# A change to a kernel

A Trainium2 kernel in raw Bass for eight cores. Each change is traced through the code before it is run; then its result is given, and at the end why.

## The inputs

From the reference program:

~~~python
kernel_name = 'mk_seq_preln_d1_jaxref_1024_4ea94b'
def setup_inputs(seed: int = 0):
    np.random.seed(seed)
    _w = jnp.asarray
    def _L0_attn_setup():
        import jax, jax.numpy as jnp
        import numpy as np
        B, T, D = (2, 2048, 1024)
        H = 16
        HD = D // H
        DL = 512
        NR = 64
        EPS = 1.1920929e-07
        def _rms_norm(x, w):
            ms = jnp.mean(jnp.square(x), axis=-1, keepdims=True)
            return x * jax.lax.rsqrt(ms + EPS) * w
        key = jax.random.key(seed)
        ks = jax.random.split(key, 10)
        s = 0.02
        return {'x': jax.random.normal(ks[0], (B, T, D), dtype=jnp.float32), 'W_DQ': jax.random.normal(ks[1], (DL, HD), dtype=jnp.float32) * s, 'W_UQ': jax.random.normal(ks[2], (HD, DL), dtype=jnp.float32) * s, 'W_DKV': jax.random.normal(ks[3], (2 * DL, HD), dtype=jnp.float32) * s, 'W_UKV': jax.random.normal(ks[4], (2 * HD, 2 * DL), dtype=jnp.float32) * s, 'W_QR': jax.random.normal(ks[5], (NR, HD), dtype=jnp.float32) * s, 'W_KR': jax.random.normal(ks[6], (NR, HD), dtype=jnp.float32) * s, 'W_O': jax.random.normal(ks[7], (HD, HD), dtype=jnp.float32) * s, 'q_norm_w': jnp.ones((HD,), dtype=jnp.float32), 'k_norm_w': jnp.ones((HD,), dtype=jnp.float32)}
    _L0_attn_in = _L0_attn_setup()
    def _L0_ffn_setup():
        import jax, jax.numpy as jnp
        import numpy as np
        N_EMBD = 1024
        N_STATE = 4096
        key = jax.random.key(seed)
        k_x, k_w1, k_b1, k_w2, k_b2 = jax.random.split(key, 5)
        x = jax.random.normal(k_x, (4, 2048, N_EMBD), dtype=jnp.float32)
        w1 = jax.random.normal(k_w1, (N_EMBD, N_STATE), dtype=jnp.float32) * (1.0 / np.sqrt(N_EMBD))
        b1 = jax.random.normal(k_b1, (N_STATE,), dtype=jnp.float32) * 0.02
        w2 = jax.random.normal(k_w2, (N_STATE, N_EMBD), dtype=jnp.float32) * (1.0 / np.sqrt(N_STATE))
        b2 = jax.random.normal(k_b2, (N_EMBD,), dtype=jnp.float32) * 0.02
        return {'x': x, 'w1': w1, 'b1': b1, 'w2': w2, 'b2': b2}
    _L0_ffn_in = _L0_ffn_setup()
    _d = {
        "L0_attn_x": _L0_attn_in["x"],
        "L0_attn_W_DQ": _L0_attn_in["W_DQ"],
        "L0_attn_W_UQ": _L0_attn_in["W_UQ"],
        "L0_attn_W_DKV": _L0_attn_in["W_DKV"],
        "L0_attn_W_UKV": _L0_attn_in["W_UKV"],
        "L0_attn_W_QR": _L0_attn_in["W_QR"],
        "L0_attn_W_KR": _L0_attn_in["W_KR"],
        "L0_attn_W_O": _L0_attn_in["W_O"],
        "L0_attn_q_norm_w": _L0_attn_in["q_norm_w"],
        "L0_attn_k_norm_w": _L0_attn_in["k_norm_w"],
        "L0_ffn_w1": _L0_ffn_in["w1"],
        "L0_ffn_b1": _L0_ffn_in["b1"],
        "L0_ffn_w2": _L0_ffn_in["w2"],
        "L0_ffn_b2": _L0_ffn_in["b2"],
    }
    _x0 = _d["L0_attn_x"]
    _d["L0_attn_x"] = jax.random.normal(jax.random.fold_in(jax.random.key(seed), 1), (32, 2048, 1024), dtype=_x0.dtype)
    del _x0
    return _d
~~~

## The kernel

This version passes the check below. Parts that the changes do not touch are left out, as marked.

~~~python
import numpy as np
import concourse.bass as bass
import concourse.mybir as mybir
from concourse.bass_utils import run_bass_kernel_spmd
from contextlib import ExitStack
F32 = mybir.dt.float32
BF16 = mybir.dt.bfloat16
AF = mybir.ActivationFunctionType
ALU = mybir.AluOpType
AX = mybir.AxisListType
B, T, D = 4, 2048, 1024
FF = 4096
H = 16
HD = 64
DL = 512
NFC = D // 128
NHC = FF // 128
NB = T // 512
NW = B * NB
NT = NW * 4
NPAIR = H // 2
NP = NW * NPAIR
NSLOT = NP * 4
LAG = 6
# ... lines 25 to 28 left out
NEG_BIG = -1e30
# ... lines 30 to 36 left out
def steps_in(gs):
    ns = qb_of(gs // 4) + 1 if 0 <= gs < NSLOT else 0
    m = (gs - LAG) // 4
    nk = qb_of(m) + 1 if 0 <= m < NP else 0
    return ns, nk, max(ns, nk, 1)
# ... lines 42 to 45 left out
def schedule():
    late = []
    first = 0
    q = 64
    evict = None
    stores = []
    credit = fill = 0.0
    for gs in range(-32, END):
        ns, nk, steps = steps_in(gs)
        m, part = divmod(gs - LAG, 4)
        w, s = divmod(gs, 32)
        combine = [("keys",) + e for e in keys_at(gs)]
        for i in range(steps):
            if i < ns:
                yield "score", gs, i
            if evict is not None:
                yield ("evict",) + evict
                stores.append([evict, 3])
                evict = None
            if i < nk:
# ... lines 66 to 77 stand in the diff
                    if q % 16 == 0:
                        evict = first - 1, q // 16 - 1
                    more = 0
                    if combine:
                        yield combine.pop(0)
                        more = 1
            for e in stores:
                e[1] -= 1
            while stores and stores[0][1] == 0:
                yield ("store",) + stores.pop(0)[0]
        for e in combine:
# ... lines 89 to 99 stand in the diff
                if q % 16 == 0:
                    evict = first - 1, q // 16 - 1
            for e, _ in stores:
                yield ("store",) + e
            stores = []
            for hc in range(NHC):
                if w > 0:
# ... lines 107 to 120 stand in the diff
            yield "evict", first - 1, q // 16
            yield "store", first - 1, q // 16
def context_slots():
    ends = {}
    done = []
    for kind, a, k in schedule():
        if kind == "context" and k == 4 * qb_of(a) + 3:
            done.append(a)
        if kind == "slot":
            ends[a] = done
            done = []
    return ends
CTX_IN = context_slots()
def tile_at(g, k):
    w, s = divmod(g, 32)
    tc, r = divmod(s - k, 4)
    if r == 0 and 0 <= tc < 4 and w + 1 < NW:
        yield (w + 1) * 4 + tc
def scaled_at(g, k):
    w, s = divmod(g, 32)
    if 0 <= s - BURST - 1 - k < 4 and 0 < w + 1 < NW:
        yield (w + 1) * 4 + s - BURST - 1 - k
# ... lines 143 to 149 stand in the diff
    x_in = nc.dram_tensor("x", [B, T, D], F32, kind="ExternalInput").ap()
    wdq_d = nc.dram_tensor("WDQ", [DL, HD], F32, kind="ExternalInput").ap()
# ... lines 152 to 154 left out
    wqr_d = nc.dram_tensor("WQR", [HD, HD], F32, kind="ExternalInput").ap()
    wkr_d = nc.dram_tensor("WKR", [HD, HD], F32, kind="ExternalInput").ap()
    wo_d = nc.dram_tensor("WO", [HD, HD], F32, kind="ExternalInput").ap()
    qw_d = nc.dram_tensor("QNW", [HD], F32, kind="ExternalInput").ap()
    kw_d = nc.dram_tensor("KNW", [HD], F32, kind="ExternalInput").ap()
    w1_d = nc.dram_tensor("W1", [D, FF], F32, kind="ExternalInput").ap()
    b1_d = nc.dram_tensor("B1", [FF], F32, kind="ExternalInput").ap()
    w2_d = nc.dram_tensor("W2", [FF, D], F32, kind="ExternalInput").ap()
    b2_d = nc.dram_tensor("B2", [D], F32, kind="ExternalInput").ap()
    y_out = nc.dram_tensor("y", [B, T, D], F32, kind="ExternalOutput").ap()
    x2s = nc.dram_tensor("x2s", [B * T, D], F32, kind="Internal").ap()
    k_s = nc.dram_tensor("k_s", [B, NPAIR, 128, T], BF16, kind="Internal").ap()
    v_s = nc.dram_tensor("v_s", [B, NPAIR, 128, 16, 128], BF16, kind="Internal").ap()
    w1_s = nc.dram_tensor("w1_s", [8, 128, NFC, 512], BF16, kind="Internal").ap()
    w2_s = nc.dram_tensor("w2_s", [8, 128, 16, 256], BF16, kind="Internal").ap()
    es = ExitStack()
    with es:
# ... lines 172 to 181 left out
        c_lneps = sb("c_lneps", [128, 1])
# ... lines 183 to 188 left out
        b2r = sb("b2r", [128, D], BF16)
        ps_s = ps("ps_s", [128, 1024])
        ps_t = ps("ps_t", [128, 1024])
        ps_f = ps("ps_f", [128, 1024])
        ps_pv = ps("ps_pv", [128, 512])
        ps_l = ps("ps_l", [128, 512])
        def sem(name):
            return nc.alloc_semaphore(name)
        def sems(name, k):
            return [nc.alloc_semaphore(f"{name}{i}") for i in range(k)]
        d_w = sem("d_w")
        d_b = sem("d_b")
        po_chain = sem("po_chain")
# ... lines 202 to 209 stand in the diff
        ac_rstd = sem("ac_rstd")
# ... lines 211 to 221 stand in the diff
        ac_rs = sem("ac_rs")
        po_xq = sem("po_xq")
        po_xk = sem("po_xk")
        d_xq = sems("d_xq", 2)
        d_xk = sems("d_xk", 4)
        d_vs = sems("d_vs", 2)
        ac_vt = sem("ac_vt")
        ac_k3 = sem("ac_k3")
        d_ks = sem("d_ks")
        d_kl = sems("d_kl", 4)
        d_vl = sems("d_vl", 2)
# ... lines 233 to 237 left out
        d_mr = sems("d_mr", 2)
        pe_t = sem("pe_t")
# ... lines 240 to 248 left out
        d_x2 = sems("d_x2", 3)
# ... lines 250 to 252 left out
        pe_h = sem("pe_h")
# ... lines 254 to 258 left out
        with ExitStack() as su:
# ... lines 260 to 278 left out
            b2_raw = tb("b2_raw", [128, D])
            b2_hi = tb("b2_hi", [128, D], BF16)
# ... lines 281 to 285 left out
        hT = sb("hT", [128, NHC * 512], BF16)
        with ExitStack() as att:
# ... lines 288 to 297 stand in the diff
            mv2 = [asb(f"mv2{i}", [128, 2], F32) for i in range(2)]
            lnv2 = [asb(f"lnv2{i}", [128, 1], F32) for i in range(2)]
            rstd2 = [asb(f"rstd2{i}", [128, 1], F32) for i in range(2)]
            x2T = asb("x2T", [128, NFC * 512])
            wst = [asb(f"wst{i}", [128, 4096]) for i in range(RING)]
            xr = [asb(f"xr{i}", [128, D], F32) for i in range(4)]
            k_sb = [asb(f"k_sb{i}", [128, T]) for i in range(4)]
# ... lines 305 to 309 left out
            xln = [asb(f"xln{i}", [128, D], F32) for i in range(2)]
# ... lines 311 to 313 left out
            kst = asb("kst", [128, 1024])
# ... lines 315 to 333 left out
        def sq_half(nt, r):
            if nt < 4:
# ... lines 336 to 346 stand in the diff
            g.memset(tri_q[:], 0.0).then_inc(po_chain, 1)
            g.memset(tri_k[:], 0.0).then_inc(po_chain, 1)
            g.memset(aux_w[:], 0.0).then_inc(po_chain, 1)
            g.wait_ge(po_chain, 4)
            g.affine_select(out=id_f[:], in_=id_f[:], compare_op=ALU.not_equal,
                            fill=1.0, base=0, pattern=[[-1, 128]],
                            channel_multiplier=1).then_inc(po_set, 1)
            g.affine_select(out=tri_q[:], in_=tri_q[:], compare_op=ALU.is_ge,
                            fill=NEG_BIG, base=0, pattern=[[-1, 128]],
                            channel_multiplier=1).then_inc(po_set, 1)
            g.affine_select(out=tri_k[:], in_=tri_k[:], compare_op=ALU.is_ge,
                            fill=NEG_BIG, base=0, pattern=[[1, 128]],
                            channel_multiplier=-1).then_inc(po_set, 1)
            g.wait_ge(po_set, 3)
            g.memset(aux_w[0:2, :], -1.0).then_inc(po_set, 1)
            g.memset(aux_w[HD:HD + 2, :], -1.0).then_inc(po_set, 1)
            g.wait_ge(po_set, 5)
            g.memset(ones_w[:], 1.0).then_inc(po_set, 1)
            g.memset(c_lneps[:], LN_EPS).then_inc(po_set, 1)
# ... lines 366 to 381 left out
            def load_x(n):
                w, tc = divmod(n, 4)
                b, qb = divmod(w, NB)
                t0 = qb * 512 + tc * 128
                dst, there, _ = x_tile(n)
                g.dma_start(out=dst[:], in_=x_in[b, t0:t0 + 128, :]).then_inc(there, 16)
            def load_xp(n):
                w, p = divmod(n, NPAIR)
                b, qb = divmod(w, NB)
                if n >= 3:
                    g.wait_ge(d_x2[n % 3], 16 * (n // 3))
# ... lines 393 to 396 left out
            def residual(n):
# ... lines 398 to 403 left out
                g.dma_start(out=x2s[w * 512:(w + 1) * 512, p * 128:(p + 1) * 128
                                    ].rearrange("(c k) f -> k c f", k=128),
                            in_=xp[n % 3][:].rearrange("p (c f) -> p c f", f=128)
                            ).then_inc(d_x2[n % 3], 16)
            def normalise(n):
                src, there, count = x_tile(n)
                g.wait_ge(there, count)
# ... lines 411 to 418 stand in the diff
                g.wait_ge(ac_rstd2, j + 1)
                if j >= 2:
# ... lines 421 to 427 stand in the diff
                if c >= RING:
                    g.wait_ge(d_sc[c % RING], 16 * (c // RING))
                    g.wait_ge(*consumed(c - RING))
                if c < 8:
                    src = w1_d[:, c * 512:(c + 1) * 512]
                    ne = 512
                else:
                    qr, half = divmod(c - 8, 2)
                    src = w2_d[half * 2048:(half + 1) * 2048, qr * 256:(qr + 1) * 256]
# ... lines 437 to 440 left out
            def scale(nt):
                wn, tc = divmod(nt, 4)
                g.wait_ge(ac_rs, scales_of(wn, tc))
                if nt >= 2:
                    g.wait_ge(d_xq[nt % 2], 16 * (nt // 2))
                g.wait_ge(d_xt[tc], 16 * (wn + 1))
                xh_h = xh[nt % 4][:].rearrange("p (h f) -> p h f", f=HD)
                rs_h = rs[:, tc * 32:(tc + 1) * 32].rearrange("p (h k) -> p h k", k=2)
                g.tensor_tensor(out=xq[nt % 2][:].rearrange("p (h f) -> p h f", f=HD),
                                in0=xh_h, in1=rs_h[:, :, 0:1].to_broadcast([128, H, HD]),
                                op=ALU.mult).then_inc(po_xq, 1)
                g.wait_ge(po_xq, nt + 1)
# ... lines 453 to 460 stand in the diff
                if kind == "first" and k % 4 == 1 and gs == 0:
                    cast_weights(k // 4 - 1 + RING)
# ... lines 463 to 472 left out
                for nt in tile_at(gs, 1):
                    normalise(nt)
                    if 2 <= nt and nt + 2 < NT:
                        g.wait_ge(po_xh, nt + 1)
# ... lines 477 to 483 left out
            for i in range(4):
                g.wait_ge(d_o[i], 16 * NW)
        def sync_program(sy):
            sy.dma_start(out=wdq_t[:].rearrange("p (c f) -> p c f", f=HD),
                         in_=wdq_d.rearrange("(c p) f -> p c f", p=128)).then_inc(d_w, 16)
            sy.dma_start(out=wuq_t[:], in_=wuq_d).then_inc(d_w, 16)
# ... lines 490 to 498 stand in the diff
                         ).then_inc(d_w, 16)
            sy.dma_start(out=b1_raw[:], in_=b1_d.rearrange("(c p) -> c p", p=128)
                         ).then_inc(d_b, 16)
            for r in range(4):
                sy.dma_start(out=b2_raw[32 * r:32 * r + 1, :],
                             in_=b2_d.rearrange("(o f) -> o f", o=1)).then_inc(d_b, 16)
            def tile_of(dst, tc):
                return dst[:].rearrange("p (c q) -> p c q", q=512)[:, :, tc * 128:(tc + 1) * 128]
            def x_transpose(n, dst):
                sy.wait_ge(po_xh, n + 1)
                sy.dma_start_transpose(out=dst, in_=xh[n % 4][:]).then_inc(d_xt[n % 4], 16)
            def store_weights(c):
                dst = w1_s[c] if c < 8 else w2_s[c - 8]
# ... lines 512 to 533 left out
            def scaled_transposes(nt):
                wn, tc = divmod(nt, 4)
                sy.wait_ge(po_xq, nt + 1)
                if wn >= 2:
                    sy.wait_ge(ac_ex, units_before(32 * (wn - 1)))
# ... lines 539 to 541 left out
                if wn > 0:
                    sy.wait_ge(ac_k3, 4 * wn)
# ... lines 544 to 552 left out
            def store(w, qr):
                b, qb = divmod(w, NB)
                sy.wait_ge(dv_y, 4 * w + qr + 1)
                sy.dma_start(out=y_out[b, qb * 512:(qb + 1) * 512, qr * 256:(qr + 1) * 256
# ... lines 557 to 562 stand in the diff
                if kind == "second" and k % 8 == 0 and gs == 0:
                    store_weights(8 + k // 8)
                if kind == "project" and k == 3:
                    store_values(gs)
                if kind == "scale":
                    scaled_transposes(gs)
                if kind == "first" and k % 4 == 1:
                    load_weights(16 * gs + k // 4 - 1 + RING)
                if kind == "second" and k % 8 == 2:
                    load_weights(16 * gs + 8 + k // 8 - 1 + RING)
                if kind == "store":
# ... lines 574 to 579 stand in the diff
                n, qt = divmod(gs, 4)
                if 1 <= n <= NP and qt == 0:
# ... lines 582 to 595 left out
                for nt in tile_at(gs, 3):
                    wn, tc = divmod(nt, 4)
                    if wn > 0:
# ... lines 599 to 622 stand in the diff
                    b, qb = divmod(wn, NB)
                    i = p // 2
# ... lines 625 to 631 stand in the diff
            wdq_c = wdq_t[:].rearrange("p (c f) -> p c f", f=HD)
            wdkv_c = wdkv_t[:].rearrange("p (c f) -> p c f", f=HD)
            t.wait_ge(d_w, 9 * 16)
            t.wait_ge(po_set, POSET)
# ... lines 636 to 639 left out
            t.transpose(su_a[0:HD, 320:384], wo_t[:], id_f[0:HD, 0:HD]).then_inc(pe_su, 1)
# ... lines 641 to 644 left out
            t.wait_ge(dv_su, 2)
# ... lines 646 to 666 left out
            t.wait_ge(d_b, 5 * 16)
            t.transpose(su_b[:, 640:640 + NHC], b1_raw[:], id_f[0:NHC, 0:NHC])
            t.wait_ge(dv_su, 4)
            t.matmul(su_b[0:HD, 512:576], wkr_t[:], t1_t[:], start=True, stop=True
                     ).then_inc(pe_su, 1)
            t.wait_ge(dv_su, 5)
            taken = None
            projected = None
            def ring_bank():
                if taken is not None:
                    t.wait_ge(*taken)
                return ps_t
            def score_unit(gs, ci):
                n, qt = divmod(gs, 4)
                w, p = divmod(n, NPAIR)
                qb = w % NB
# ... lines 683 to 689 stand in the diff
                if u >= 1:
                    t.wait_ge(dv_s, u)
                if projected is not None:
                    t.wait_ge(*projected)
                for hi in range(2):
# ... lines 695 to 739 left out
            def context(m, kb):
# ... lines 741 to 754 left out
                for hi in range(2):
                    i = t.matmul(ps_l[hi * HD:(hi + 1) * HD, q0:512], ones_w[:],
                                 p_t[tb_n % 4][:, hi * 512 + q0:(hi + 1) * 512],
                                 start=(kb == 0), stop=(kb == last))
                i.then_inc(pe_pv, 1)
            def project(nt, r):
                wn, tc = divmod(nt, 4)
                if r == 0:
# ... lines 763 to 780 stand in the diff
                for j in range(2):
                    c0 = (p0 + j) * 512
                    t.matmul(bank[:, j * 512:(j + 1) * 512], a_bd[:], xkT[:, c0:c0 + 512],
                             start=True, stop=False)
                    i = t.matmul(bank[:, j * 512:(j + 1) * 512], b_bd[:], xT[:, c0:c0 + 512],
                                 start=False, stop=True)
                i.then_inc(pe_t, 1)
            def first_layer(w, hc):
                k = w * NHC + hc
                c = 16 * w + hc // 4
                bank = (ps_f, ps_t)[hc % 4 // 2][:, hc % 2 * 512:(hc % 2 + 1) * 512]
                if hc == 0:
                    for i in range(2):
                        t.wait_ge(d_x2t[i], 16 * (2 * w + 2))
# ... lines 795 to 807 left out
                i.then_inc(pe_h, 1)
            def second_layer(w, q):
                qr, part = divmod(q, 16)
                c = 16 * w + 8 + q // 8
# ... lines 812 to 818 stand in the diff
                    if qr > 0:
                        t.wait_ge(dv_y, 4 * w + qr)
                    for j in range(2):
                        r0 = j * HD
                        t.matmul(ps_f[:, j * 512:(j + 1) * 512], bias_w[r0:r0 + HD, :],
# ... lines 824 to 835 left out
            for kind, a, k in schedule():
                if kind == "score":
                    score_unit(a, k)
                    projected = None
# ... lines 840 to 845 stand in the diff
                elif kind == "context":
                    context(a, k)
                elif kind == "first":
                    first_layer(a, k)
                    taken = ac_h, a * NHC + k + 1
                elif kind == "second":
                    second_layer(a, k)
                elif kind == "keys":
                    keys(a, k)
                    taken = ac_k3, 4 * a + k // 2 + 1
        def dve_program(v):
# ... lines 857 to 873 stand in the diff
            v.tensor_copy(wuqT[:], su_a[:, 0:256])
            v.tensor_copy(wqrT[:], su_a[0:HD, 256:320])
            v.tensor_copy(woT[:], su_a[0:HD, 320:384]).then_inc(dv_su, 1)
            v.wait_ge(pe_su, 2)
            v.tensor_copy(wukvT[:], su_b[:, :]).then_inc(dv_su, 1)
            v.wait_ge(pe_su, 3)
            v.wait_ge(d_w, 9 * 16)
# ... lines 881 to 889 left out
            i.then_inc(dv_su, 1)
            v.wait_ge(pe_su, 4)
            v.wait_ge(po_set, POSET)
# ... lines 893 to 901 left out
            i.then_inc(dv_su, 1)
            v.wait_ge(pe_su, 5)
            for r0 in (0, HD):
# ... lines 905 to 932 stand in the diff
                if m > 0:
# ... lines 934 to 946 left out
            def divide(m):
                v.wait_ge(ac_rl, m + 1)
                if m >= 2:
# ... lines 950 to 955 stand in the diff
                    n, qt = divmod(a, 4)
# ... lines 957 to 977 left out
                elif kind == "slot":
                    if summed is not None:
                        divide(summed)
                        summed = None
                    if 0 <= a < NSLOT and a % 4 == 3:
# ... lines 983 to 992 stand in the diff
                elif kind == "project" and k % 2 == 1:
                    v.wait_ge(ac_vt, 4 * a + k + 1)
# ... lines 995 to 997 left out
                    half = sq_half(a, k)
# ... lines 999 to 1004 stand in the diff
                    for j in range(2):
                        i = v.tensor_tensor(out=xr[k][:, j * 512:(j + 1) * 512],
                                            in0=ps_f[:, j * 512:(j + 1) * 512],
                                            in1=xr[k][:, j * 512:(j + 1) * 512], op=ALU.add)
                    i.then_inc(dv_y, 1)
        def act_program(a):
            def ln_rstd(n):
# ... lines 1012 to 1028 stand in the diff
                a.activation(out=rstd2[j % 2][:], in_=lnv2[j % 2][:], func=AF.Exp, scale=-0.5
                             ).then_inc(ac_rstd2, 1)
# ... lines 1031 to 1037 stand in the diff
                            in_=k_s[b, p, :, 0:512 * (qb + 1)]).then_inc(d_kl[n % 4], 16)
            def load_v(n):
                w, p = divmod(n, NPAIR)
# ... lines 1041 to 1049 left out
            def exp_block(m, kb, unit):
                q0 = max(0, kb - 4 * qb_of(m)) * 128
                tb_n = units_before(4 * m) + kb
                a.wait_ge(pe_t, unit + 1)
                if tb_n >= 4:
                    a.wait_ge(pe_pv, tb_n - 3)
                a.activation(
                    out=p_t[tb_n % 4][:].rearrange("p (h q) -> p h q", q=512)[:, :, q0:512],
                    in_=ps_t[:].rearrange("p (h q) -> p h q", q=512)[:, :, q0:512],
                    func=AF.Exp).then_inc(ac_ex, 1)
            def projected(nt, r):
                a.wait_ge(pe_pj, 4 * nt + r + 1)
                before = 2 * nt + r // 2 - (1 if nt < 4 else 0)
                if r % 2 == 0 and before > 0:
# ... lines 1064 to 1070 stand in the diff
                    in_=src[:, :, :, 0:128], func=AF.Square)
                a.activation(
                    out=vtok[nt % 2][:, r * 256:(r + 1) * 256].rearrange(
                        "p (j h e) -> p h j e", h=2, e=64),
                    in_=src[:, :, :, 128:192], func=AF.Copy).then_inc(ac_vt, 1)
            def rms(wn, t0, nt):
                c = slice(t0 * 32, (t0 + nt) * 32)
                n = scales_of(wn, t0 + nt - 1)
                a.wait_ge(dv_ms, 8 * wn + 2 * (t0 + nt))
                if wn > 0:
                    a.wait_ge(po_xk, 4 * wn)
                a.activation(out=lnr[:, c], in_=ms[:, c], func=AF.Ln, bias=c_rmseps[:],
                             scale=1.0 / HD).then_inc(ac_lnr, 1)
                a.wait_ge(ac_lnr, n)
                a.activation(out=rs[:, c], in_=lnr[:, c], func=AF.Exp, scale=-0.5
                             ).then_inc(ac_rs, 1)
# ... lines 1087 to 1095 stand in the diff
                if m > 0:
                    a.wait_ge(dv_cx, m)
# ... lines 1098 to 1103 stand in the diff
                    exp_block(b, k, ring)
                    ring += 1
                elif kind == "context" and k == 4 * qb_of(b) + 3:
                    inverse_sum(b)
# ... lines 1108 to 1125 stand in the diff
                elif kind == "project":
                    projected(b, k)
                elif kind == "scale":
                    rms(0, b, 1)
                elif kind == "first":
                    bank = (ps_f, ps_t)[k % 4 // 2]
                    c0 = k % 2 * 512
                    a.wait_ge(pe_h, b * NHC + k + 1)
                    if k == 0 and b > 0:
                        a.wait_ge(pe_y, 8 * b)
                    a.activation(out=hT[:, k * 512:(k + 1) * 512], in_=bank[:, c0:c0 + 512],
                                 func=AF.Gelu, bias=b1col[:, k:k + 1]).then_inc(ac_h, 1)
# ... lines 1138 to 1169 left out
~~~

## The check

Each version is built for the chip and then run in the instruction-level simulator with its race detector on. The run must end, and the outputs must be finite and agree with the reference within bounds. A version can fail by a data race, a semaphore race, a deadlock, NaN or inf, wrong values, a read of memory that it has not written, or a refusal by the build. The simulator fills memory that was never written with NaN and refuses most reads of bytes that still belong to an earlier tile.

## Change 1, to the kernel above

~~~diff
--- before.py
+++ after.py
@@ -66,12 +66,13 @@
                 yield "block", m, part * nk + i
                 late.append((m, part * nk + i))
             credit = min(credit + fill, 4)
+            last = 64 if first < NW - 1 else 32
             if len(late) > 2 or (late and nk == 0):
                 while len(late) > 1 or (late and nk == 0):
                     yield ("context",) + late.pop(0)
             else:
-                more = 1 if combine and q < 64 else 0
-                while evict is None and q < 64 and (credit >= 1 or more):
+                more = 1 if combine and q < last else 0
+                while evict is None and q < last and (credit >= 1 or more):
                     yield "second", first - 1, q
                     credit -= 1
                     q += 1
@@ -89,11 +90,18 @@
             yield e
         yield "slot", gs, 0
         if s == BURST:
+            if w == NW:
+                for e, _ in stores:
+                    yield ("store",) + e
+                stores = []
+                yield "tail", 0, 0
             while q < 64 or evict is not None:
                 if evict is not None:
                     yield ("evict",) + evict
                     stores.append([evict, 0])
                     evict = None
+                    if w == NW and q < 64:
+                        yield "tail", 1, 0
                     continue
                 yield "second", first - 1, q
                 q += 1
@@ -107,14 +115,16 @@
                     yield "first", first, hc
                 if hc % 2 == 1 and w + 1 < NW:
                     yield "project", (w + 1) * 4 + hc // 8, hc // 2 % 4
-                if hc % 8 == 7 and w < 0:
-                    yield "scale", hc // 8, 0
+                if hc % 8 == 1 and hc > 8 and w < 0:
+                    yield "scale", hc // 8 - 1, 0
+            if w < 0:
+                yield "scale", 3, 0
             if w > 0:
                 first += 1
                 q = 0
                 credit = 0.0
-                steps = sum(steps_in(g)[2] for g in range(gs + 1, gs + 33))
-                fill = (66 if first < NW - 1 else 44) / steps
+                steps = sum(steps_in(g)[2] for g in range(gs + 1, min(gs + 33, NSLOT + LAG)))
+                fill = (66 if first < NW - 1 else 34) / max(steps, 1)
     for q in range(64):
         yield "second", first - 1, q
         if q % 16 == 15:
@@ -143,7 +153,7 @@
 def ffn_tile_at(g, k):
     w, s = divmod(g, 32)
     tc, r = divmod(s - 9 - k, 2)
-    if r == 0 and 0 <= tc < 4 and w > 0:
+    if r == 0 and 0 <= tc < 4 and 0 < w < NW:
         yield w - 1, tc
 def build_program():
     nc = bass.Bass("TRN2", target_bir_lowering=False)
@@ -202,8 +212,10 @@
         po_set = sem("po_set")
         pe_su = sem("pe_su")
         dv_su = sem("dv_su")
+        ac_b2 = sem("ac_b2")
+        dv_k0 = sem("dv_k0")
         d_x = sems("d_x", 2)
-        d_x0 = sems("d_x0", 2)
+        d_x0 = sems("d_xfirst", 4)
         dv_bs = sem("dv_bs")
         dv_bn = sem("dv_bn")
         ac_lnv = sem("ac_lnv")
@@ -211,11 +223,12 @@
         po_xh = sem("po_xh")
         d_xt = sems("d_xt", 4)
         d_x2l = sems("d_x2l", 2)
+        d_xe = sems("d_xlast", 2)
         dv_bs2 = sem("dv_bs2")
         dv_bn2 = sem("dv_bn2")
         ac_lnv2 = sem("ac_lnv2")
         ac_rstd2 = sem("ac_rstd2")
-        po_x2h = sem("po_x2h")
+        x2_h = sem("x2_h")
         d_x2t = sems("d_x2t", 2)
         dv_ms = sem("dv_ms")
         ac_lnr = sem("ac_lnr")
@@ -288,10 +301,10 @@
             def asb(name, shape, dt=BF16):
                 return att.enter_context(nc.sbuf_tensor(name, shape, dt))
             xh = [asb(f"xh{i}", [128, D]) for i in range(4)]
-            bst = [asb(f"bst{i}", [128, 12], F32) for i in range(2)]
-            mv = [asb(f"mv{i}", [128, 2], F32) for i in range(2)]
-            lnv = [asb(f"lnv{i}", [128, 1], F32) for i in range(2)]
-            rstd = [asb(f"rstd{i}", [128, 1], F32) for i in range(2)]
+            bst = [asb(f"bst{i}", [128, 12], F32) for i in range(4)]
+            mv = [asb(f"mv{i}", [128, 2], F32) for i in range(4)]
+            lnv = [asb(f"lnv{i}", [128, 1], F32) for i in range(4)]
+            rstd = [asb(f"rstd{i}", [128, 1], F32) for i in range(4)]
             xl2 = [asb(f"xl2{i}", [128, D], F32) for i in range(2)]
             x2h = [asb(f"x2h{i}", [128, D]) for i in range(2)]
             bst2 = [asb(f"bst2{i}", [128, 12], F32) for i in range(2)]
@@ -336,11 +349,23 @@
                 return x2T[:, r // 2 * 1024:(r // 2 + 1) * 1024]
             return sq[:]
         def x_tile(n):
-            if n in (2, 3):
-                return xl2[n - 2], d_x0[n - 2], 16
-            return xln[n % 2], d_x[n % 2], 16 * (n // 2 + 1 - (1 if n > 3 else 0))
+            if n < 4:
+                return (xln[0], xln[1], xl2[0], xl2[1])[n], d_x0[n], 16
+            return xln[n % 2], d_x[n % 2], 16 * (n // 2 - 1)
         def scales_of(wn, tc):
             return tc + 1 if wn == 0 else wn + 4
+        def unit_bank(nt, r):
+            return (ps_s, ps_t, ps_f)[(4 * nt + r) % 3] if nt < 4 else ps_s
+        def keys_bank(wn, p0):
+            return ps_f if wn == 0 and p0 % 4 == 2 else ps_t
+        def keys_tile(wn, p0):
+            if wn == 0 and p0 > 0:
+                return x2T[:, (p0 // 2 + 1) % 4 * 1024:((p0 // 2 + 1) % 4 + 1) * 1024]
+            return kst[:]
+        def x2_tile(j):
+            if j >= NT - 2:
+                return xln[j % 2], d_xe[j % 2], 16
+            return xl2[j % 2], d_x2l[j % 2], 16 * (j // 2 + 1)
         POSET = 21
         def pool_program(g):
             g.memset(id_f[:], 0.0).then_inc(po_chain, 1)
@@ -411,8 +436,8 @@
                 g.wait_ge(ac_rstd, n + 1)
                 if n >= 4:
                     g.wait_ge(d_xk[n % 4], 16 * (n // 4))
-                g.tensor_scalar(out=xh[n % 4][:], in0=src[:], scalar1=mv[n % 2][:, 0:1],
-                                scalar2=rstd[n % 2][:], op0=ALU.subtract, op1=ALU.mult
+                g.tensor_scalar(out=xh[n % 4][:], in0=src[:], scalar1=mv[n % 4][:, 0:1],
+                                scalar2=rstd[n % 4][:], op0=ALU.subtract, op1=ALU.mult
                                 ).then_inc(po_xh, 1)
             def normalise2(j):
                 g.wait_ge(d_x2l[j % 2], 16 * (j // 2 + 1))
@@ -421,7 +446,7 @@
                     g.wait_ge(d_x2t[j % 2], 16 * (j // 2))
                 g.tensor_scalar(out=x2h[j % 2][:], in0=xl2[j % 2][:], scalar1=mv2[j % 2][:, 0:1],
                                 scalar2=rstd2[j % 2][:], op0=ALU.subtract, op1=ALU.mult
-                                ).then_inc(po_x2h, 1)
+                                ).then_inc(x2_h, 1)
             def cast_weights(c):
                 if c >= 16:
                     return
@@ -453,8 +478,6 @@
                 g.tensor_tensor(out=xh_h, in0=xh_h,
                                 in1=rs_h[:, :, 1:2].to_broadcast([128, H, HD]),
                                 op=ALU.mult).then_inc(po_xk, 1)
-            for n in range(4):
-                load_x(n)
             for kind, gs, k in schedule():
                 if kind == "scale":
                     scale(gs)
@@ -490,9 +513,6 @@
             sy.dma_start(out=wdkv_t[:].rearrange("p (c f) -> p c f", f=HD),
                          in_=wdkv_d.rearrange("(c p) f -> p c f", p=128)).then_inc(d_w, 16)
             sy.dma_start(out=wukv_t[:], in_=wukv_d).then_inc(d_w, 16)
-            sy.dma_start(out=wqr_t[:], in_=wqr_d).then_inc(d_w, 16)
-            sy.dma_start(out=wkr_t[:], in_=wkr_d).then_inc(d_w, 16)
-            sy.dma_start(out=wo_t[:], in_=wo_d).then_inc(d_w, 16)
             sy.dma_start(out=qw_col[:], in_=qw_d.rearrange("(f o) -> f o", o=1)
                          ).then_inc(d_w, 16)
             sy.dma_start(out=kw_col[:], in_=kw_d.rearrange("(f o) -> f o", o=1)
@@ -557,6 +577,30 @@
                                        ].rearrange("(c p) f -> p c f", p=128),
                              in_=xr[qr][:].rearrange("p (c f) -> p c f", f=256)
                              ).then_inc(d_o[qr], 16)
+            def load_rows(wf, tc):
+                j = wf * 4 + tc
+                if tc == 0:
+                    done = NPAIR * (wf + 1)
+                    for i in range(3):
+                        sy.wait_ge(d_x2[i], 16 * ((done - 1 - i) // 3 + 1))
+                if j >= NT - 2:
+                    sy.wait_ge(po_xh, NT)
+                elif j >= 2:
+                    sy.wait_ge(x2_h, j - 1)
+                else:
+                    sy.wait_ge(po_xh, 4)
+                dst, there, _ = x2_tile(j)
+                sy.dma_start(out=dst[:], in_=x2s[j * 128:(j + 1) * 128, :]).then_inc(there, 16)
+            def rows_transpose(wf, tc):
+                j = wf * 4 + tc
+                sy.wait_ge(x2_h, j + 1)
+                if tc == 0:
+                    if wf > 0:
+                        sy.wait_ge(pe_h, wf * NHC)
+                    else:
+                        sy.wait_ge(d_ks, 16 * 4)
+                sy.dma_start_transpose(out=tile_of(x2T, tc), in_=x2h[j % 2][:]
+                                       ).then_inc(d_x2t[j % 2], 16)
             for kind, gs, k in schedule():
                 if kind == "first" and k % 4 == 0 and gs == 0:
                     store_weights(k // 4)
@@ -574,6 +618,12 @@
                     store(gs, k)
                 if kind == "first" and k >= 28:
                     fetch(gs, k - 28)
+                if kind == "tail":
+                    for tc in range(4):
+                        if gs == 0:
+                            load_rows(NW - 1, tc)
+                        else:
+                            rows_transpose(NW - 1, tc)
                 if kind != "slot":
                     continue
                 w, s = divmod(gs, 32)
@@ -599,24 +649,9 @@
                         sy.wait_ge(ac_k3, 4 * wn)
                     x_transpose(nt, tile_of(xT, tc))
                 for wf, tc in ffn_tile_at(gs, 0):
-                    j = wf * 4 + tc
-                    if tc == 0:
-                        done = NPAIR * (wf + 1)
-                        for i in range(3):
-                            sy.wait_ge(d_x2[i], 16 * ((done - 1 - i) // 3 + 1))
-                    if j >= 2:
-                        sy.wait_ge(po_x2h, j - 1)
-                    else:
-                        sy.wait_ge(po_xh, 4)
-                    sy.dma_start(out=xl2[j % 2][:], in_=x2s[j * 128:(j + 1) * 128, :]
-                                 ).then_inc(d_x2l[j % 2], 16)
+                    load_rows(wf, tc)
                 for wf, tc in ffn_tile_at(gs, 5):
-                    j = wf * 4 + tc
-                    sy.wait_ge(po_x2h, j + 1)
-                    if wf > 0 and tc == 0:
-                        sy.wait_ge(pe_h, wf * NHC)
-                    sy.dma_start_transpose(out=tile_of(x2T, tc), in_=x2h[j % 2][:]
-                                           ).then_inc(d_x2t[j % 2], 16)
+                    rows_transpose(wf, tc)
                 for nt in scaled_at(gs, 1):
                     scaled_transposes(nt)
                 for wn, p in keys_at(gs):
@@ -625,7 +660,7 @@
                     sy.wait_ge(ac_k3, 4 * wn + i + 1)
                     sy.dma_start(out=k_s[b, p:p + 2, :, qb * 512:(qb + 1) * 512
                                          ].rearrange("r k t -> k r t"),
-                                 in_=kst[:].rearrange("p (r t) -> p r t", t=512)
+                                 in_=keys_tile(wn, p).rearrange("p (r t) -> p r t", t=512)
                                  ).then_inc(d_ks, 16)
         def pe_program(t):
             su_a, su_b = ps_t, ps_f
@@ -683,7 +718,10 @@
                 u = units_before(gs) + ci
                 wd = min(512, 128 * (4 * qb + qt + 1) - ci * 512)
                 if qt == 0 and ci == 0:
-                    t.wait_ge(d_kl[n % 4], 16 * (n // 4 + 1))
+                    if n >= 4:
+                        t.wait_ge(d_kl[n % 4], 16 * (n // 4))
+                    else:
+                        t.wait_ge(dv_k0, n + 1)
                     if p == 0:
                         for i in range(2):
                             t.wait_ge(d_xq[i], 16 * (2 * w + 2))
@@ -763,18 +801,28 @@
                     t.wait_ge(d_xt[tc], 16 * (wn + 1))
                     if tc == 0 and wn > 0:
                         t.wait_ge(dv_s, units_before(32 * (wn - 1) + BURST + 1))
-                if 4 * nt + r > 0:
+                if wn > 0:
                     t.wait_ge(ac_vt, 4 * nt + r)
+                elif 4 * nt + r >= 3:
+                    t.wait_ge(ac_vt, 4 * nt + r - 2)
                 for j in range(2):
                     c0 = (2 * r + j) * 512 + tc * 128
                     for hi in range(2):
                         r0 = hi * HD
-                        i = t.matmul(ps_s[:, hi * 512 + j * 192:hi * 512 + (j + 1) * 192],
+                        i = t.matmul(unit_bank(nt, r)[:, hi * 512 + j * 192:
+                                                      hi * 512 + (j + 1) * 192],
                                      xT[r0:r0 + HD, c0:c0 + 128],
                                      wqkv[r0:r0 + HD, :], start=True, stop=True)
                 i.then_inc(pe_pj, 1)
             def keys(wn, p0):
-                bank = ring_bank()
+                if wn == 0:
+                    bank = keys_bank(wn, p0)
+                    t.wait_ge(ac_vt, 16)
+                    if p0 >= 4:
+                        t.wait_ge(ac_k3, p0 // 2 - 1)
+                        t.wait_ge(dv_k0, p0 - 2)
+                else:
+                    bank = ring_bank()
                 if p0 == 0:
                     for i in range(4):
                         t.wait_ge(d_xk[i], 16 * (wn + 1))
@@ -812,7 +860,7 @@
                 if q == 0:
                     t.wait_ge(ac_h, (w + 1) * NHC)
                     if w == 0:
-                        t.wait_ge(dv_su, 7)
+                        t.wait_ge(dv_su, 6)
                 if q % 8 == 0:
                     t.wait_ge(*arrived(c))
                 if part == 0:
@@ -840,6 +888,8 @@
                 elif kind == "project":
                     project(a, k)
                     projected = ac_vt, 4 * a + k + 1
+                    if a < 4:
+                        taken = projected
                 elif kind == "block":
                     key_block(a, k)
                     taken = ac_ex, units_before(4 * a) + k + 1
@@ -857,17 +907,17 @@
             def ln_stats(n):
                 src, there, count = x_tile(n)
                 v.wait_ge(there, count)
-                if n >= 2:
-                    v.wait_ge(dv_bn, n - 1)
+                if n >= 4:
+                    v.wait_ge(dv_bn, n - 3)
                 for half in range(2):
-                    i = v.bn_stats(out=bst[n % 2][:, half * 6:half * 6 + 6],
+                    i = v.bn_stats(out=bst[n % 4][:, half * 6:half * 6 + 6],
                                    in_=src[:, half * 512:(half + 1) * 512])
                 i.then_inc(dv_bs, 1)
                 v.wait_ge(dv_bs, n + 1)
-                if n >= 2:
-                    v.wait_ge(po_xh, n - 1)
-                v.bn_aggr(out=mv[n % 2][:], in_=bst[n % 2][:]).then_inc(dv_bn, 1)
-            for n in range(2):
+                if n >= 4:
+                    v.wait_ge(po_xh, n - 3)
+                v.bn_aggr(out=mv[n % 4][:], in_=bst[n % 4][:]).then_inc(dv_bn, 1)
+            for n in range(4):
                 ln_stats(n)
             su_a, su_b = ps_t, ps_f
             v.wait_ge(pe_su, 1)
@@ -905,28 +955,32 @@
                 i = v.tensor_scalar(out=b_bd[r0:r0 + HD, r0:r0 + HD], in0=su_b[0:HD, 512:576],
                                     scalar1=0.125, scalar2=None, op0=ALU.mult)
             v.tensor_copy(b1col[:], su_b[:, 640:640 + NHC]).then_inc(dv_su, 1)
-            def split_bias():
-                for r0 in (32, 96):
-                    i = v.tensor_copy(b2_hi[r0:r0 + 1, :], b2_raw[r0:r0 + 1, :])
-                i.then_inc(dv_su, 1)
-                v.wait_ge(dv_su, 6)
+            def bias_rest():
+                v.wait_ge(ac_b2, 1)
                 for r0 in (0, HD):
-                    v.tensor_copy(b2r[r0:r0 + 1, :], b2_raw[r0:r0 + 1, :])
                     i = v.tensor_tensor(out=b2r[r0 + 32:r0 + 33, :], in0=b2_raw[r0 + 32:r0 + 33, :],
                                         in1=b2_hi[r0 + 32:r0 + 33, :], op=ALU.subtract)
                 i.then_inc(dv_su, 1)
             def ln_stats2(j):
-                v.wait_ge(d_x2l[j % 2], 16 * (j // 2 + 1))
+                src, there, count = x2_tile(j)
+                v.wait_ge(there, count)
                 if j >= 2:
                     v.wait_ge(dv_bn2, j - 1)
                 for half in range(2):
                     i = v.bn_stats(out=bst2[j % 2][:, half * 6:half * 6 + 6],
-                                   in_=xl2[j % 2][:, half * 512:(half + 1) * 512])
+                                   in_=src[:, half * 512:(half + 1) * 512])
                 i.then_inc(dv_bs2, 1)
                 v.wait_ge(dv_bs2, j + 1)
                 if j >= 2:
-                    v.wait_ge(po_x2h, j - 1)
+                    v.wait_ge(x2_h, j - 1)
                 v.bn_aggr(out=mv2[j % 2][:], in_=bst2[j % 2][:]).then_inc(dv_bn2, 1)
+            def last_normalise(j):
+                src, there, count = x2_tile(j)
+                v.wait_ge(ac_rstd2, j + 1)
+                v.wait_ge(d_x2t[j % 2], 16 * (j // 2))
+                v.tensor_scalar(out=x2h[j % 2][:], in0=src[:], scalar1=mv2[j % 2][:, 0:1],
+                                scalar2=rstd2[j % 2][:], op0=ALU.subtract, op1=ALU.mult
+                                ).then_inc(x2_h, 1)
             def row_max(m):
                 nu = qb_of(m) + 1
                 v.wait_ge(dv_s, units_before(4 * m + 4))
@@ -950,6 +1004,11 @@
                     v.wait_ge(d_cx[m % 2], 16 * (m // 2))
                 v.tensor_tensor(out=cx[m % 2][:], in0=ps_pv[:, :], in1=rl[:], op=ALU.mult
                                 ).then_inc(dv_cx, 1)
+            def first_keys(p0):
+                v.wait_ge(pe_t, p0 // 2 + 1)
+                for j in range(2):
+                    v.tensor_copy(k_sb[p0 + j][:, 0:512],
+                                  keys_bank(0, p0)[:, j * 512:(j + 1) * 512]).then_inc(dv_k0, 1)
             summed = None
             for kind, a, k in schedule():
                 if kind == "score":
@@ -983,10 +1042,8 @@
                         row_max(a // 4)
                     if a == NSLOT:
                         split_max(NP - 1)
-                    if a == -4:
-                        split_bias()
                     for nt in tile_at(a, 0):
-                        if nt >= 2:
+                        if nt >= 4:
                             ln_stats(nt)
                     for wf, tc in ffn_tile_at(a, 2):
                         ln_stats2(wf * 4 + tc)
@@ -999,6 +1056,22 @@
                     v.tensor_reduce(out=ms[:, c0:c0 + 16],
                                     in_=half.rearrange("p (h f) -> p h f", f=HD),
                                     axis=AX.X, op=ALU.add).then_inc(dv_ms, 1)
+                    if a == 3 and k == 3:
+                        bias_rest()
+                elif kind == "keys" and a == 0 and k < 4:
+                    first_keys(k)
+                elif kind == "tail":
+                    j = NT - 4
+                    if a == 0:
+                        ln_stats2(j)
+                        ln_stats2(j + 1)
+                        last_normalise(j)
+                        ln_stats2(j + 2)
+                    else:
+                        last_normalise(j + 1)
+                        ln_stats2(j + 3)
+                        last_normalise(j + 2)
+                        last_normalise(j + 3)
                 elif kind == "evict":
                     v.wait_ge(pe_y, 8 * a + 2 * k + 2)
                     v.wait_ge(d_xr[k], 16 * (a + 1))
@@ -1012,17 +1085,17 @@
                 a.wait_ge(dv_bn, n + 1)
                 if n == 0:
                     a.wait_ge(po_set, POSET)
-                if n >= 2:
-                    a.wait_ge(po_xh, n - 1)
-                a.activation(out=lnv[n % 2][:], in_=mv[n % 2][:, 1:2], func=AF.Ln, bias=c_lneps[:]
+                if n >= 4:
+                    a.wait_ge(po_xh, n - 3)
+                a.activation(out=lnv[n % 4][:], in_=mv[n % 4][:, 1:2], func=AF.Ln, bias=c_lneps[:]
                              ).then_inc(ac_lnv, 1)
                 a.wait_ge(ac_lnv, n + 1)
-                a.activation(out=rstd[n % 2][:], in_=lnv[n % 2][:], func=AF.Exp, scale=-0.5
+                a.activation(out=rstd[n % 4][:], in_=lnv[n % 4][:], func=AF.Exp, scale=-0.5
                              ).then_inc(ac_rstd, 1)
             def ln_rstd2(j):
                 a.wait_ge(dv_bn2, j + 1)
                 if j >= 2:
-                    a.wait_ge(po_x2h, j - 1)
+                    a.wait_ge(x2_h, j - 1)
                 a.activation(out=lnv2[j % 2][:], in_=mv2[j % 2][:, 1:2], func=AF.Ln,
                              bias=c_lneps[:]).then_inc(ac_lnv2, 1)
                 a.wait_ge(ac_lnv2, j + 1)
@@ -1031,7 +1104,7 @@
             def load_k(n):
                 w, p = divmod(n, NPAIR)
                 b, qb = divmod(w, NB)
-                a.wait_ge(d_ks, 16 * (4 * w + p // 2 + 1))
+                a.wait_ge(d_ks, 16 * (4 * w + p // 2 + 1 if w > 0 else 4))
                 if n >= 4:
                     a.wait_ge(ac_ex, units_before(4 * (n - 3)))
                 a.dma_start(out=k_sb[n % 4][:, 0:512 * (qb + 1)],
@@ -1064,7 +1137,7 @@
                     a.wait_ge(dv_ms, before)
                 if r == 0 and nt >= 2:
                     a.wait_ge(d_vs[nt % 2], 16 * (nt // 2))
-                src = ps_s[:].rearrange("p (h c) -> p h c", c=512)[:, :, 0:384
+                src = unit_bank(nt, r)[:].rearrange("p (h c) -> p h c", c=512)[:, :, 0:384
                                                   ].rearrange("p h (j e) -> p h j e", e=192)
                 a.activation(
                     out=sq_half(nt, r)[:, r % 2 * 512:(r % 2 + 1) * 512].rearrange("p (j h e) -> p h j e", h=2, e=128),
@@ -1087,9 +1160,9 @@
             def combined(wn, p0, unit):
                 i = 4 * wn + p0 // 2
                 a.wait_ge(pe_t, unit + 1)
-                if i >= 1:
+                if wn > 0:
                     a.wait_ge(d_ks, 16 * i)
-                a.activation(out=kst[:], in_=ps_t[:], func=AF.Copy
+                a.activation(out=keys_tile(wn, p0), in_=keys_bank(wn, p0)[:], func=AF.Copy
                              ).then_inc(ac_k3, 1)
             def inverse_sum(m):
                 a.wait_ge(pe_pv, units_before(4 * m + 4))
@@ -1098,6 +1171,24 @@
                 a.activation(out=rl[:], in_=ps_l[:, :], func=AF.Ln).then_inc(ac_ll, 1)
                 a.wait_ge(ac_ll, m + 1)
                 a.activation(out=rl[:], in_=rl[:], func=AF.Exp, scale=-1.0).then_inc(ac_rl, 1)
+            for n in (0, 1):
+                dst, there, _ = x_tile(n)
+                a.dma_start(out=dst[:], in_=x_in[0, n * 128:(n + 1) * 128, :]).then_inc(there, 16)
+            a.dma_start(out=wqr_t[:], in_=wqr_d).then_inc(d_w, 16)
+            a.dma_start(out=wkr_t[:], in_=wkr_d).then_inc(d_w, 16)
+            a.dma_start(out=wo_t[:], in_=wo_d).then_inc(d_w, 16)
+            for n in (2, 3):
+                dst, there, _ = x_tile(n)
+                a.dma_start(out=dst[:], in_=x_in[0, n * 128:(n + 1) * 128, :]).then_inc(there, 16)
+            for n in range(4):
+                ln_rstd(n)
+            a.wait_ge(d_b, 5 * 16)
+            a.wait_ge(po_set, POSET)
+            for r0 in (0, HD):
+                a.activation(out=b2_hi[r0 + 32:r0 + 33, :], in_=b2_raw[r0 + 32:r0 + 33, :],
+                             func=AF.Copy)
+                i = a.activation(out=b2r[r0:r0 + 1, :], in_=b2_raw[r0:r0 + 1, :], func=AF.Copy)
+            i.then_inc(ac_b2, 1)
             ring = 0
             for kind, b, k in schedule():
                 if kind == "block":
@@ -1108,18 +1199,22 @@
                     if b + 2 < NP:
                         load_v(b + 2)
                 elif kind == "slot":
-                    for n in range(NP):
+                    for n in range(4, NP):
                         if b == 4 * n - (3 if n % NPAIR == 0 else 6):
                             load_k(n)
                     if b in (0, 1):
                         load_v(b)
                     for nt in tile_at(b, 1):
-                        ln_rstd(nt)
+                        if nt >= 4:
+                            ln_rstd(nt)
                     for wf, tc in ffn_tile_at(b, 3):
                         ln_rstd2(wf * 4 + tc)
                     for nt in scaled_at(b, 0):
                         if nt % 4 == 0:
                             rms(nt // 4, 0, 4)
+                elif kind == "tail":
+                    for j in range(NT - 4, NT - 1) if b == 0 else (NT - 1,):
+                        ln_rstd2(j)
                 elif kind == "keys":
                     combined(b, k, ring)
                     ring += 1
~~~

### Trace

1. Hunks in order.
- Schedule: `last` caps early second-layer units at 32 once `first` reaches NW - 1. New events are `tail 0` and `tail 1`, "scale" 0 to 2 come later, and `fill` changes. `ffn_tile_at` stops at w < NW.
- Semaphores: new `ac_b2`, `dv_k0` and `d_xe`, four `d_x0`, and `po_x2h` becomes `x2_h`.
- Buffers: bst, mv, lnv and rstd become 4 deep.
- Helpers: `x_tile`, `unit_bank` (ps_s/ps_t/ps_f), `keys_bank` (ps_t/ps_f), `keys_tile` (kst/x2T), `x2_tile`.
- Pool: mod-4 indices; the first loads move away.
- Sync: three weight loads removed; `load_rows`, `rows_transpose`, tail handling, key stores from `keys_tile`.
- PE: waits on `dv_k0` and `ac_vt`, new banks, `dv_su` 6.
- DVE: four early stats, `bias_rest`, `last_normalise`, `first_keys`, tail.
- ACT: early DMAs, four `ln_rstd`, bias copies, `load_k` from n = 4, tail.

2. Start-up. ACT issues x tiles 0 to 3 on `d_x0[n]`, each waited at 16. Sync keeps six `d_w` loads and ACT adds three, so 9*16 = 144 is still the total, and only the full total appears in printed waits. DVE runs `ln_stats(0..3)` with no reuse wait, on four distinct slots. ACT `ln_rstd(0)` waits `dv_bn` 1 and POSET. Neither needs a later ACT action, so no cycle forms.

3. Statistics depth. For n = 4, `dv_bn` >= 1 frees bst[0] and `po_xh` >= 1 frees mv[0]. ACT also waits `po_xh` >= 1 before lnv[0]. Tile 4 is the first load on `d_x[0]`, count 16*(4//2-1) = 16; n = 63 gives 16*30, matching odd tiles 5..63. Growth is 128 bytes per partition before padding; the total cannot be formed.

4. Bias. `dv_su` reaches 5 at b1col. `bias_rest` adds one, making 6, which is what PE now awaits. Does ACT read bytes not loaded? It waits `d_b` 80 and POSET, so the b2r memset precedes its rows 0 and 64. DVE waits `ac_b2` before reading b2_hi rows 32 and 96, exactly the rows ACT wrote. b2_raw's scope ends before hT is allocated; the first hT write is at burst w = 1, while `bias_rest` is in burst w = -1, and PE second layer awaits it. ACT's first gelu needs `pe_h`, whose data follow far later DVE work.

5. First projections. Index 0, 1, 2 use ps_s, ps_t, ps_f. Index 3 returns to ps_s and waits `ac_vt` >= 1; index 15 waits 13, so unit 12 is drained. ps_t and ps_f held setup data; PE waited `dv_su` 5 after their last DVE reads. Unit 16 (wn = 1) waits `ac_vt` 16.

6. Scale order. hc = 9 yields project(1,0), then scale 0; hc = 17 and 25 give 1 and 2; scale 3 follows hc = 31. `rms(0,0,1)` waits `dv_ms` 2, supplied by tile 0's k = 1 and 3. `rms(0,3,1)` waits 8, all produced earlier.

7. Keys, window 0. p0 = 0, 2, 4, 6 go to ps_t, ps_f, ps_t, ps_f. All wait `ac_vt` 16. p0 = 4 waits `ac_k3` 1 and `dv_k0` 2; p0 = 6 waits `ac_k3` 2 and `dv_k0` 4. Both readers of the old bank are finished. The next ring user waits `taken` = `ac_k3` 4.

8. Do ACT `combined` and DVE `first_keys` meet in one bank? Both await only `pe_t` for p0 = 0 and 2, then both read the same PSUM banks. The Trainium skill's PSUM page says that on silicon even a read against a read by two engines collides. Nothing printed orders them. No byte is written meanwhile, so it is a race only if the checker models read-read bank conflicts. This stays an open risk.

9. Key staging. `keys_tile` gives kst, then x2T columns 2048.., 3072.., and 0... The last overlaps a squares half; ACT passed `dv_ms` 8 in rms before. `rows_transpose(0,0)` waits `d_ks` 64, covering all four stores. Could a window 1 store help meet 64? `combined(1,0)` itself waits `d_ks` 64 before `ac_k3` 5, so no. `load_k(4..7)` waits 64 at slot 10 or later. `keys_at` is left out; the old `load_k(0)` at slot -3 needed the first store, and a late p0 = 6 cannot be judged from the print.

10. k_sb. `first_keys(0)` and `(2)` fill k_sb[0..3] columns 0:512, and `dv_k0` reaches 4. Scores n = 0..3 wait n+1. n = 4 waits `d_kl[0]` 16, now its first load; n = 127 waits 16*31 and 31 loads exist on that slot. Reuse waits `ac_ex`, as printed.

11. How many `tail 1` events occur? At the w = 15 burst `first` becomes 15, so `last` = 32. Fill is 34 over all steps to slot 517, each slot having 4. Alternate steps take second units and the credit cap is 4, so 32 is reached around slot 517. Slots 518 to 512+BURST then have nk = 0 and drain any pending evict, since tile_at's k = 3 with tc = 3 puts BURST above that range. At the burst q = 32 and evict is None. It reaches 48, evicts, yields one `tail 1`; at 64 the condition q < 64 fails. Exactly one.

12. Tail 0. Sync loads j = 60 after `x2_h` 59 and 61 after `x2_h` 60, then 62 and 63 into xln after `po_xh` 64. DVE: stats 60, 61, normalise 60 (`ac_rstd2` 61, `d_x2t[0]` 480 = 30 transposes), stats 62 (`x2_h` 61, its own). ACT: 60, 61, 62; the last awaits `x2_h` 61 and `dv_bn2` 63, both supplied. Pool's 60th `x2_h` increment precedes DVE's first, because stats 61 needs load 61, which waited for 60.

13. Tail 1. DVE normalises 61, takes stats 63, then awaits `d_x2t[0]` 496. Sync's transpose 60 needs `x2_h` 61 and `pe_h` 480, both earlier, so it lands. Normalise 63 needs ACT `ln_rstd2(63)`, fed by `dv_bn2` 64 and `x2_h` 62. PE's units from 48 need `dv_y` from the evict preceding the tail on DVE. `first_layer(15,0)` needs 512 on both `d_x2t`, and 32 transposes each exist. No cycle.

14. Weighing. Counts, banks and reuse waits close. The riskiest new access is DVE's read of ps_t/ps_f beside ACT's; its data hazards are closed by `t.wait_ge(dv_k0, p0 - 2)` and the `ac_k3` wait, leaving only the read-read bank conflict. Left-out `keys_at` adds a little doubt. The forecast is that the version passes, with a data race report as the chief alternative.

Verdict before the run: it passes the check (chance of passing: 71 in 100).

### Result

The version failed with a data race.

~~~text
PsumBankConflict: PSUM bank conflict (core 0): DVE READ(ps_t) and the earlier Activation READ(ps_t) both use PSUM bank 2, partitions 0-31, and nothing orders them: the earlier instruction is Activation instruction #60 and engine DVE is only synchronized with Activation instructions through #59.
Prior Instruction I-42053 : ACT Activation out=[dt.bfloat16@kst_set:[[1024, 128], [1, 1024]]] in=[dt.float32@ps_t_set:[[1024, 128], [1, 1024]], 0, 1, 0] func=ActivationFunctionType.Copy  update:S[ac_k3]++1
Current Instruction I-36467 : DVE TensorCopy out=[dt.bfloat16@k_sb0_set:[[2048, 128], [1, 512]]] in=[dt.float32@ps_t_set:[[1024, 128], [1, 512]]]  update:S[dv_k0]++1
~~~

## Trying a fix

Step 8 of the trace found this. In `first_keys(0)` the DVE read of `ps_t` waits only for `pe_t` 1, while Activation instruction #60, the `combined` copy to `kst`, reads bank 2; its `ac_k3` increment is not awaited. The `ps_f` pair has the same gap. Each copy needs a wait on `ac_k3`.

~~~diff
--- before.py
+++ after.py
@@ -1007,4 +1007,5 @@
             def first_keys(p0):
                 v.wait_ge(pe_t, p0 // 2 + 1)
+                v.wait_ge(ac_k3, p0 // 2 + 1)
                 for j in range(2):
                     v.tensor_copy(k_sb[p0 + j][:, 0:512],
~~~

DVE now reads `ps_t` after `ac_k3` 1 and `ps_f` after `ac_k3` 2, so both shared reads are ordered. ACT's copies depend only on PE and on earlier DVE work, so no cycle appears. PE already holds rewrites of both tensors until `dv_k0` 2 and 4. The wait adds no count and no space. The remaining risk is a fault hidden behind this one, in the left-out `keys_at` or in the tail. Chance of passing: 79 in 100.

The patched version passed the check.

The run confirms that ordering the two readers clears the conflict and that no second fault was hidden behind it; the patched version was not run on a chip. The patch cures the fault. It holds both DVE copies until the whole ACT copy of the two-bank tensor is done, so it also orders reads of different banks, which the rule does not ask for. The kept `pe_t` wait is now implied by `ac_k3`. A wait in `combined` on `dv_k0` could order the pair the other way.

## Why change 1 failed

The rule that decides the case is the checker's, and the Trainium skill's PSUM page agrees: two engines may not touch one PSUM bank and partition quadrant unordered, read against read included. Before the change ACT alone read the key bank, and `load_k` filled `k_sb` by DMA from `k_s`, so no second reader existed.

A chip would probably be harmed too. That page reports ScalarE read with VectorE read raising `PSUM_COLLISION` in every execute measured with overlapping streams, readers mostly getting wrong data. Here one matmul increment releases both, so overlap is likely (not run).

The trace in hindsight. Step 8 reached the fault and did not call it. It wrote "a race only if the checker models read-read bank conflicts" and left it as "an open risk". That assumed the check might be laxer than the chip rule, and nothing printed supports the assumption. Comparing the two waits, `v.wait_ge(pe_t, p0 // 2 + 1)` and `a.wait_ge(pe_t, unit + 1)`, with the skill page's rule was enough to forecast a data race.

Step 7's "Both readers of the old bank are finished" is true of the next write to the bank. It says nothing about the two readers against each other. Step 14's "Counts, banks and reuse waits close" is false for the banks: the two readers of `ps_t`, and the two of `ps_f`, were unordered. It then ranked a conflict that no line orders below a pass. The doubts about the left-out `keys_at` came to nothing: the patched version passed with one added wait. The recounted values in steps 3, 5, 7, 12 and 13 hold.

To carry over. When a change gives a PSUM bank a second reader on another engine, look for a wait, direct or through other engines, that orders the two accesses wherever they share a bank and a 32-partition quadrant. Accesses to different banks, or to different quadrants of one bank, need no such order. A shared wait on the matmul's increment leaves them in conflict on the bank even though nobody writes.
